# A change to a kernel

A Trainium2 kernel in Tile for eight cores. Each change is traced through the code before it is run; then its result is given, and at the end why.

## The inputs

From the reference program:

~~~python
kernel_name = 'mk_decoder_postln_d1_seqx_r2_06634d'
~~~

The reference program's inputs, by name, type and shape, before any split over the cores:

~~~text
x: bfloat16 [8, 512, 512]
ctx_2048: bfloat16 [8, 512, 1024]
mask_BxS2_fk1: bfloat16 [8, 512]
L0_attn_pos: bfloat16 [1023, 1, 512]
L0_attn_in_proj_weight: bfloat16 [1536, 512]
L0_attn_in_proj_bias: bfloat16 [1536]
L0_attn_pos_proj_weight: bfloat16 [512, 512]
L0_attn_pos_proj_bias: bfloat16 [512]
L0_attn_out_proj_weight: bfloat16 [512, 512]
L0_attn_out_proj_bias: bfloat16 [512]
L0_attn_r_w_bias: bfloat16 [16, 32]
L0_attn_r_r_bias: bfloat16 [16, 32]
L0_xattn_W_src: bfloat16 [1024, 1024]
L0_xattn_b_src: bfloat16 [1024]
L0_xattn_W_tgt: bfloat16 [512, 512]
L0_xattn_b_tgt: bfloat16 [512]
L0_xattn_W_out: bfloat16 [512, 1024]
L0_xattn_b_out: bfloat16 [512]
L0_ffn_w1: bfloat16 [2048, 512]
L0_ffn_b1: bfloat16 [2048]
L0_ffn_w2: bfloat16 [512, 2048]
L0_ffn_b2: bfloat16 [512]
~~~

## The kernel

This version passes the check below.

~~~python
import numpy as np
import ml_dtypes
import concourse.bass as bass
from concourse import mybir
F32 = mybir.dt.float32
BF = mybir.dt.bfloat16
F16 = mybir.dt.float16
ALU = mybir.AluOpType
ACT = mybir.ActivationFunctionType
AX = mybir.AxisListType
ALL8 = ("core_a", "core_b", "hbm")
GROUPS = [list(range(8))]
def input_shard_spec():
    return {
        "x": (None, ALL8, None),
        "ctx_2048": (ALL8, None, None),
        "mask_BxS2_fk1": (ALL8, None),
        "L0_attn_pos_proj_bias": (ALL8,),
        "L0_attn_pos_proj_weight": (ALL8, None),
        "L0_attn_out_proj_weight": (ALL8, None),
        "L0_xattn_W_src": (ALL8, None),
        "L0_xattn_W_tgt": (ALL8, None),
        "L0_xattn_W_out": (ALL8, None),
        "L0_ffn_w1": (ALL8, None),
        "L0_ffn_w2": (None, ALL8),
    }
def _consts():
    bf = ml_dtypes.bfloat16
    ident = np.eye(128, dtype=np.float32).astype(bf)
    rel = np.zeros((128, 4, 4, 4, 8), np.float32)
    for hg in range(4):
        for h4 in range(4):
            for j in range(8):
                rel[hg * 32 + h4 * 8 + j, h4, hg, :, j] = 1.0
    ind = np.zeros((128, 128), np.float32)
    for q in range(128):
        ind[(q % 32) // 8, q] = 1.0
    neg = np.zeros((128, 16, 4, 8), np.float32)
    for p in range(4):
        neg[p] = -1e30
        neg[p, :, p, :] = 0.0
    bm = np.zeros((128, 32), np.float32)
    for h4 in range(4):
        bm[32 * h4 : 32 * h4 + 32, 8 * h4 : 8 * h4 + 8] = 1.0
    bo = np.zeros((128, 4, 8), np.float32)
    for m in range(4):
        bo[0:64, m, 2 * m] = 1.0
        bo[64:128, m, 2 * m + 1] = 1.0
    rest = np.concatenate([ind, bm, rel.reshape(128, 512), neg.reshape(128, 512), bo.reshape(128, 32)], axis=1)
    return ident, rest.astype(bf)
def kernel(tc, ins, outs):
    nc = tc.nc
    out = outs[0]
    c_ident, c_rest = _consts()
    d_ident = nc.inline_tensor(c_ident, name="c_ident")
    d_rest = nc.inline_tensor(c_rest, name="c_rest")
    from contextlib import ExitStack
    with ExitStack() as es:
        P = es.enter_context(tc.sbuf_pool(name="persist", bufs=1))
        W2 = es.enter_context(tc.sbuf_pool(name="work2", bufs=2))
        W4 = es.enter_context(tc.sbuf_pool(name="work4", bufs=4))
        PS = es.enter_context(tc.psum_pool(name="ps", bufs=3))
        PB = es.enter_context(tc.psum_pool(name="pb", bufs=2))
        PT = es.enter_context(tc.psum_pool(name="pt", bufs=1))
        def psb(name="ps"):
            return PS.tile([128, 512], F32, name=name, tag="ps")
        def psc(name="st", dt=F32):
            return PB.tile([128, 2, 512], dt, name=name, tag="st")
        one1 = P.tile([1, 128], BF, name="one1")
        nc.vector.memset(one1[:], 1.0)
        one8 = P.tile([8, 1], BF, name="one8")
        nc.vector.memset(one8[:], 1.0)
        mhalf = P.tile([128, 1], F32, name="mhalf")
        nc.vector.memset(mhalf[:], -0.5)
        warm = P.tile([1, 1], F32, name="warm")
        nc.scalar.activation(warm[:], mhalf[0:1, :], ACT.Exp)
        ident = P.tile([128, 128], BF, name="ident")
        nc.sync.dma_start(out=ident[:], in_=d_ident[:, :])
        xn = P.tile([128, 4, 512], BF, name="xn", tag="t5")
        natI = P.tile([128, 12, 512], BF, name="natI", tag="gA")
        wi = ins["L0_attn_in_proj_weight"]
        def load_i(c):
            nc.sync.dma_start(
                out=natI[:, 4 * c : 4 * c + 4, :],
                in_=wi[512 * c : 512 * c + 512, :].rearrange("(m p) e -> p m e", p=128),
            )
        for i in range(4):
            nc.sync.dma_start(
                out=xn[:, i, :],
                in_=ins["x"][:, 16 * i : 16 * i + 16, :].rearrange("t s e -> s t e"),
            )
        natP = P.tile([64, 512], BF, name="natP", tag="np")
        nc.scalar.dma_start(out=natP[:], in_=ins["L0_attn_pos_proj_weight"][:, :])
        posn = P.tile([16, 512], BF, name="posn")
        nc.scalar.dma_start(out=posn[0:15, :], in_=ins["L0_attn_pos"][0:15, :, :].rearrange("r o e -> r (o e)"))
        load_i(0)
        load_i(1)
        brow = P.tile([64, 128], BF, name="brow")
        def bload(r0, n, src, eng=None):
            (eng or nc.sync).dma_start(out=brow[r0 : r0 + n, :], in_=src.rearrange("(c p) -> c p", p=128))
        bload(0, 8, ins["L0_attn_in_proj_bias"][0:1024], nc.scalar)
        bload(8, 4, ins["L0_attn_r_w_bias"][:, :].rearrange("h d -> (h d)"), nc.scalar)
        bload(12, 4, ins["L0_attn_r_r_bias"][:, :].rearrange("h d -> (h d)"), nc.scalar)
        for k in range(2):
            nc.scalar.dma_start(
                out=brow[16:17, 64 * k : 64 * k + 64],
                in_=ins["L0_attn_pos_proj_bias"][:].rearrange("(o p) -> o p", o=1),
            )
        rows = P.tile([1, 4, 512], BF, name="rows")
        def rload(k, src, eng):
            eng.dma_start(out=rows[:, k, :], in_=src.rearrange("(o p) -> o p", o=1))
        rload(0, ins["L0_attn_in_proj_bias"][1024:1536], nc.scalar)
        natS = P.tile([128, 1024], BF, name="natS", tag="u4")
        nc.sync.dma_start(out=natS[:], in_=ins["L0_xattn_W_src"][:, :])
        load_i(2)
        crest = P.tile([128, 1216], BF, name="crest")
        nc.sync.dma_start(out=crest[:], in_=d_rest[:, :])
        cind = crest[:, 0:128]
        cbm = crest[:, 128:160]
        crel = crest[:, 160:672].rearrange("p (r c) -> p r c", r=4)
        cneg = crest[:, 672:1184]
        cbo = crest[:, 1184:1216].rearrange("p (m h) -> p m h", m=4)
        natW = P.tile([128, 3072], BF, name="natW", tag="t6")
        natC = natW[:, 0:512]
        nc.sync.dma_start(out=natC[0:64, :], in_=ins["L0_attn_out_proj_weight"][:, :])
        nc.sync.dma_start(out=natC[64:128, :], in_=ins["L0_xattn_W_tgt"][:, :])
        ctxn = P.tile([128, 4, 1024], BF, name="ctxn", tag="gC")
        nc.sync.dma_start(out=ctxn[:], in_=ins["ctx_2048"][0, :, :].rearrange("(i p) f -> p i f", p=128))
        natD = natW[:, 512:1024]
        nc.sync.dma_start(out=natD[0:64, :], in_=ins["L0_xattn_W_out"][:, 0:512])
        nc.sync.dma_start(out=natD[64:128, :], in_=ins["L0_xattn_W_out"][:, 512:1024])
        nat1 = natW[:, 1024:2048].rearrange("p (a e) -> p a e", a=2)
        nc.sync.dma_start(out=nat1, in_=ins["L0_ffn_w1"][:, :].rearrange("(a p) e -> p a e", p=128))
        nat2 = natW[:, 2048:3072].rearrange("p (d h) -> p d h", d=4)
        nc.sync.dma_start(out=nat2, in_=ins["L0_ffn_w2"][:, :].rearrange("(d p) h -> p d h", p=128))
        brow2 = P.tile([64, 128], BF, name="brow2")
        def bload2(r0, n, src):
            nc.sync.dma_start(out=brow2[r0 : r0 + n, :], in_=src.rearrange("(c p) -> c p", p=128))
        bload2(0, 4, ins["L0_xattn_b_src"][0:512])
        bload2(4, 4, ins["L0_xattn_b_tgt"][:])
        bload2(8, 16, ins["L0_ffn_b1"][:])
        bload2(24, 4, ins["mask_BxS2_fk1"][0, :])
        rload(1, ins["L0_attn_out_proj_bias"][:], nc.sync)
        rload(2, ins["L0_xattn_b_src"][512:1024], nc.sync)
        rload(3, ins["L0_xattn_b_out"][:], nc.sync)
        maskb = P.tile([128, 512], BF, name="maskb")
        nc.sync.dma_start(out=maskb[:], in_=ins["mask_BxS2_fk1"][0, :].partition_broadcast(128))
        b2b = P.tile([128, 512], BF, name="b2b")
        nc.sync.dma_start(out=b2b[:], in_=ins["L0_ffn_b2"][:].partition_broadcast(128))
        flip = [0]
        def evac(dst, src):
            flip[0] ^= 1
            if flip[0]:
                nc.vector.tensor_copy(dst, src)
            else:
                nc.scalar.copy(dst, src)
        def tp(blocks, kind="tp"):
            pool = {"tp": PT, "st": PB, "ps": PS}[kind]
            t = pool.tile([128, len(blocks), 128], BF, name="t_" + kind, tag=kind)
            for k, b in enumerate(blocks):
                n = b.shape[0]
                nc.tensor.transpose(t[:, k, 0:n], b, ident[0:n, 0:n])
            return t
        wI = P.tile([128, 4, 1536], BF, name="wI", tag="gB")
        xT = P.tile([128, 4, 512], BF, name="xT")
        def in_t(m, kind):
            t = tp([natI[:, m, 128 * e : 128 * e + 128] for e in range(4)], kind)
            evac(wI[:, :, 128 * m : 128 * m + 128], t[:])
        for i in range(4):
            t = tp([xn[:, i, 128 * e : 128 * e + 128] for e in range(4)], ("ps", "st")[i % 2])
            evac(xT[:, :, 128 * i : 128 * i + 128], t[:])
        bt_ps = PT.tile([128, 17], BF, name="bt_ps", tag="tp")
        nc.tensor.transpose(bt_ps[:, 0:17], brow[0:17, :], ident[0:17, 0:17])
        bT = P.tile([128, 17], F32, name="bT")
        nc.vector.tensor_copy(bT[:], bt_ps[:])
        bqw = P.tile([128, 4], F32, name="bqw")
        nc.vector.tensor_tensor(bqw[:], bT[:, 0:4], bT[:, 8:12], ALU.add)
        bqr = P.tile([128, 4], F32, name="bqr")
        nc.vector.tensor_tensor(bqr[:], bT[:, 0:4], bT[:, 12:16], ALU.add)
        for m in range(4):
            in_t(m, ("ps", "st")[m % 2])
        posT = P.tile([128, 4, 16], BF, name="posT")
        t = tp([posn[0:15, 128 * e : 128 * e + 128] for e in range(4)])
        nc.vector.tensor_copy(posT[:, :, 0:15], t[:, :, 0:15])
        sP = P.tile([128, 4, 2, 64], BF, name="sP")
        t = tp([natP[:, 128 * e : 128 * e + 128] for e in range(4)])
        nc.vector.tensor_copy(sP[:, :, 0, :], t[:, :, 0:64])
        nc.scalar.copy(sP[:, :, 1, :], t[:, :, 0:64])
        pps = PS.tile([128, 16], F32, name="pps", tag="ps")
        for e in range(4):
            nc.tensor.matmul(pps[:, 0:15], sP[:, e, :, :].rearrange("p a f -> p (a f)"), posT[:, e, 0:15], start=(e == 0), stop=(e == 3))
        pmine = P.tile([128, 16], BF, name="pmine")
        nc.vector.memset(pmine[:], 0.0)
        nc.vector.tensor_scalar(pmine[:, 0:15], pps[:, 0:15], bT[:, 16:17], None, ALU.add)
        pall = P.tile([128, 8, 16], BF, name="pall")
        with tc.collective(replica_groups=GROUPS, shared_outs=[pall[:]], sems=1) as cc:
            inc = cc.remote_dma_broadcast_einops(pall[:], pmine[:], remote_sem=cc.sems[0], repeat="R p f -> S p R f")
            cc.wait_inc(cc.sems[0], inc, acquire=[pall[:]])
        qq = P.tile([128, 2, 4, 512], BF, name="qq", tag="qq")
        qT = qq[:, 0, :, :]
        qrT = qq[:, 1, :, :]
        kT = P.tile([128, 4, 512], BF, name="kT", tag="t1")
        vS = P.tile([128, 4, 512], BF, name="vS", tag="t2")
        for m in range(4):
            ps = psb()
            for e in range(4):
                nc.tensor.matmul(ps[:], wI[:, e, 128 * m : 128 * m + 128], xT[:, e, :], start=(e == 0), stop=(e == 3))
            nc.scalar.activation(qT[:, m, :], ps[:], ACT.Identity, bias=bqw[:, m : m + 1])
            nc.vector.tensor_scalar(qrT[:, m, :], ps[:], bqr[:, m : m + 1], None, ALU.add)
        sSrc = P.tile([128, 8, 128], BF, name="sSrc", tag="u0")
        sO = P.tile([128, 4, 64], BF, name="sO")
        sT = P.tile([128, 4, 64], BF, name="sT")
        sD = P.tile([128, 4, 128], BF, name="sD", tag="u3")
        s1 = P.tile([128, 4, 256], BF, name="s1", tag="u1")
        s2 = P.tile([128, 2, 512], F16, name="s2", tag="u2")
        wSrc = P.tile([128, 8, 8, 128], BF, name="wSrc", tag="gW")
        wO = P.tile([128, 8, 4, 64], BF, name="wO")
        wT = P.tile([128, 4, 8, 64], BF, name="wT")
        wD = P.tile([128, 8, 4, 128], BF, name="wD")
        w1 = P.tile([128, 8, 4, 256], BF, name="w1")
        w2 = P.tile([128, 8, 2, 512], F16, name="w2")
        t = tp([natS[:, 128 * f : 128 * f + 128] for f in range(8)], "st")
        nc.vector.tensor_copy(sSrc[:, 0:4, :], t[:, 0:4, :])
        nc.scalar.copy(sSrc[:, 4:8, :], t[:, 4:8, :])
        for m in range(4, 8):
            in_t(m, ("ps", "st")[m % 2])
        for m in range(4):
            ps = psb()
            for e in range(4):
                nc.tensor.matmul(ps[:], wI[:, e, 512 + 128 * m : 512 + 128 * m + 128], xT[:, e, :], start=(e == 0), stop=(e == 3))
            nc.scalar.activation(kT[:, m, :], ps[:], ACT.Identity, bias=bT[:, 4 + m : 5 + m])
        t = tp([natC[:, 128 * f : 128 * f + 128] for f in range(4)] + [natD[:, 128 * f : 128 * f + 128] for f in range(4)], "st")
        nc.vector.tensor_copy(sO[:], t[:, 0:4, 0:64])
        nc.vector.tensor_copy(sT[:], t[:, 0:4, 64:128])
        nc.scalar.copy(sD[:], t[:, 4:8, :])
        with tc.collective(
            replica_groups=GROUPS,
            shared_outs=[wSrc[:], wO[:], wT[:], wD[:]],
            sems=4,
        ) as cc:
            sends = [
                (wSrc, sSrc, "R p e f -> S p R e f"),
                (wO, sO, "R p e f -> S p R e f"),
                (wT, sT, "R p e f -> S p e R f"),
                (wD, sD, "R p e f -> S p R e f"),
            ]
            incs = []
            for k, (d, s, pat) in enumerate(sends):
                incs.append(cc.remote_dma_broadcast_einops(d[:], s[:], remote_sem=cc.sems[k], repeat=pat))
            for k, (d, s, pat) in enumerate(sends):
                cc.wait_inc(cc.sems[k], incs[k], acquire=[d[:]])
        bt2 = PT.tile([128, 28], BF, name="bt2", tag="tp")
        nc.tensor.transpose(bt2[:], brow2[0:28, :], ident[0:28, 0:28])
        bU = P.tile([128, 28], F32, name="bU")
        nc.vector.tensor_copy(bU[:], bt2[:])
        maskp = bU[:, 24:28]
        cT = P.tile([128, 8, 512], BF, name="cT", tag="gD")
        for i in range(4):
            t = tp([ctxn[:, i, 128 * f : 128 * f + 128] for f in range(8)], "ps")
            nc.vector.tensor_copy(cT[:, 0:4, 128 * i : 128 * i + 128], t[:, 0:4, :])
            nc.scalar.copy(cT[:, 4:8, 128 * i : 128 * i + 128], t[:, 4:8, :])
        psb15 = P.tile([128, 4, 15], BF, name="psb15")
        pbd = P.tile([128, 8, 4, 4, 8], BF, name="pbd")
        pav = pall[:].rearrange("p (g a) f -> p g a f", a=2)
        for a in range(2):
            nc.vector.tensor_copy(psb15[64 * a : 64 * a + 64, :, :], pav[64 * a : 64 * a + 64, :, a, 0:15])
        for i in range(8):
            nc.vector.tensor_tensor(
                pbd[:, i, :, :, :],
                psb15[:, :, 7 - i : 15 - i].unsqueeze(2).to_broadcast([128, 4, 4, 8]),
                cbm.rearrange("p (h j) -> p h j", h=4).unsqueeze(1).to_broadcast([128, 4, 4, 8]),
                ALU.mult,
            )
        hps = psb("hps")
        hv = hps[:].rearrange("p (s t) -> p t s", t=8)
        for hg in range(4):
            qv = qrT[:, hg, :].rearrange("p (s t) -> p t s", t=8)
            for i in range(8):
                nc.tensor.matmul(
                    hv[32 * hg : 32 * hg + 32, i, :], pbd[:, i, hg, :, :].rearrange("p h j -> p (h j)"), qv[:, i, :], start=True, stop=True
                )
        hsb = P.tile([128, 512], BF, name="hsb")
        nc.vector.tensor_copy(hsb[:], hps[:])
        ctxT = P.tile([128, 4, 512], BF, name="ctxT", tag="t3")
        scale1 = float(1.0 / np.sqrt(32.0))
        pT = P.tile([128, 4, 512], BF, name="pT", tag="t4")
        for rr in range(2):
            st = psc("sps")
            for r in (2 * rr, 2 * rr + 1):
                sp = st[:, r % 2, :]
                nc.tensor.matmul(sp, cind, cneg, start=True, stop=False, skip_group_check=True)
                for i in range(4):
                    nc.tensor.matmul(
                        sp[:, 128 * i : 128 * i + 128], hsb[:, 128 * i : 128 * i + 128], crel[:, r, :],
                        start=False, stop=False, skip_group_check=True,
                    )
                for i in range(4):
                    for hg in range(4):
                        for j in range(4):
                            tok = slice(128 * i + 32 * j, 128 * i + 32 * j + 32)
                            co = 128 * i + 32 * hg
                            nc.tensor.matmul(
                                sp[32 * j : 32 * j + 32, co : co + 32],
                                qT[32 * r : 32 * r + 32, hg, tok], kT[32 * r : 32 * r + 32, hg, tok],
                                start=False, stop=True, skip_group_check=True,
                                tile_position=(32 * r, 32 * j),
                            )
            for r in (2 * rr, 2 * rr + 1):
                s3 = st[:, r % 2, :].rearrange("p (g k) -> p g k", k=32)
                mx = W2.tile([128, 16], F32, name="mx")
                nc.vector.tensor_reduce(mx[:], s3, AX.X, ALU.max)
                d = W4.tile([128, 16, 32], F32, name="dsub", tag="f0")
                nc.vector.tensor_tensor(d[:], s3, mx[:].unsqueeze(2).to_broadcast([128, 16, 32]), ALU.subtract)
                ex = W2.tile([128, 16, 32], F32, name="ex", tag="ex")
                nc.scalar.activation(ex[:], d[:], ACT.Exp, scale=scale1)
                sm = W2.tile([128, 16], F32, name="sm")
                nc.vector.tensor_reduce(sm[:], ex[:], AX.X, ALU.add)
                rs = W2.tile([128, 16], F32, name="rs")
                nc.vector.reciprocal(rs[:], sm[:])
                pn = W4.tile([128, 16, 32], BF, name="pn", tag="h0")
                eng = nc.gpsimd if r < 2 else nc.vector
                eng.tensor_tensor(pn[:], ex[:], rs[:].unsqueeze(2).to_broadcast([128, 16, 32]), ALU.mult)
                nc.vector.transpose(pT[:, r, :], pn[:].rearrange("p g k -> p (g k)"))
        for m in range(8, 12):
            in_t(m, "ps")
        for i in range(4):
            ps = psb()
            nc.tensor.matmul(ps[:], one1[:], rows[:, 0, :], start=True, stop=False)
            for e in range(4):
                nc.tensor.matmul(ps[:], xT[:, e, 128 * i : 128 * i + 128], wI[:, e, 1024:1536], start=False, stop=(e == 3))
            nc.scalar.copy(vS[:, i, :], ps[:])
        KT = P.tile([128, 4, 512], BF, name="KT", tag="KT")
        def k_proj(m):
            ps = psb()
            for f in range(8):
                nc.tensor.matmul(ps[:], wSrc[:, m, f, :], cT[:, f, :], start=(f == 0), stop=(f == 7))
            nc.vector.scalar_tensor_tensor(KT[:, m, :], ps[:], bU[:, m : m + 1], maskb[:], ALU.add, ALU.mult)
        k_proj(0)
        k_proj(1)
        negm = P.tile([128, 512], BF, name="negm")
        nc.vector.tensor_scalar(negm[:], maskb[:], 0.0, -1e30, ALU.is_equal, ALU.mult)
        V = P.tile([128, 4, 8, 65], BF, name="V")
        nc.vector.tensor_scalar(
            V[:, :, :, 64], maskp.unsqueeze(2).to_broadcast([128, 4, 8]), 0.0, None, ALU.not_equal
        )
        def v_proj(i):
            ps = psb()
            nc.tensor.matmul(ps[:], one1[:], rows[:, 2, :], start=True, stop=False)
            for f in range(8):
                nc.tensor.matmul(ps[:], cT[:, f, 128 * i : 128 * i + 128], wSrc[:, 4:8, f, :], start=False, stop=(f == 7))
            nc.scalar.activation(
                V[:, i, :, 0:64], ps[:].rearrange("p (h d) -> p h d", h=8), ACT.Copy, scale=maskp[:, i : i + 1]
            )
        def head_norms(t, name):
            nps = psb()
            for m in range(4):
                sq = W4.tile([128, 512], BF, name="sq", tag="h0")
                nc.gpsimd.tensor_tensor(sq[:], t[:, m, :], t[:, m, :], ALU.mult)
                nc.tensor.matmul(nps[0:8, :], cbo[:, m, :], sq[:], start=(m == 0), stop=(m == 3))
            mxn = P.tile([8, 1], F32, name=name)
            nc.vector.tensor_reduce(mxn[:], nps[0:8, :], AX.X, ALU.max)
            return mxn
        ops = [psc("ops") for _ in range(2)]
        for r in range(4):
            for i in range(4):
                for hg in range(4):
                    for j in range(4):
                        co = 128 * i + 32 * hg
                        ho = 128 * hg + 32 * r
                        nc.tensor.matmul(
                            ops[j // 2][32 * r : 32 * r + 32, j % 2, co : co + 32],
                            vS[32 * j : 32 * j + 32, i, ho : ho + 32],
                            pT[32 * j : 32 * j + 32, r, co : co + 32],
                            start=True, stop=True, skip_group_check=True,
                            tile_position=(32 * j, 32 * r),
                        )
        for j in range(4):
            evac(
                ctxT[:].rearrange("p g (i j q) -> p j i g q", i=4, j=4)[:, j, :, :, :],
                ops[j // 2][:, j % 2, :].rearrange("p (i g q) -> p i g q", i=4, g=4),
            )
        def layernorm(r, dst, act=False):
            st = W4.tile([128, 6], F32, name="st")
            nc.vector.bn_stats(st[:], r)
            mv = W4.tile([128, 2], F32, name="mv")
            nc.vector.bn_aggr(mv[:], st[:])
            rstd = W4.tile([128, 1], F32, name="rstd")
            ve = W4.tile([128, 1], F32, name="ve")
            nc.vector.tensor_scalar(ve[:], mv[:, 1:2], 1e-5, None, ALU.add)
            nc.gpsimd.tensor_tensor(rstd[:], ve[:], mhalf[:], ALU.pow)
            if act:
                nmr = W4.tile([128, 1], F32, name="nmr")
                nc.vector.scalar_tensor_tensor(nmr[:], mv[:, 0:1], -1.0, rstd[:], ALU.mult, ALU.mult)
                nc.scalar.activation(dst, r, ACT.Identity, bias=nmr[:], scale=rstd[:])
            else:
                nc.vector.tensor_scalar(dst, r, mv[:, 0:1], rstd[:], ALU.subtract, ALU.mult)
        sA = P.tile([128, 8, 4, 64], BF, name="sA", tag="t5")
        xA = P.tile([128, 4, 8, 64], BF, name="xA", tag="xA")
        for i in range(4):
            ps = psb()
            nc.tensor.matmul(ps[:], one1[:], rows[:, 1, :], start=True, stop=False, skip_group_check=True)
            for e in range(4):
                nc.tensor.matmul(
                    ps[:, 128 * e : 128 * e + 128], xT[:, e, 128 * i : 128 * i + 128], ident[:],
                    start=False, stop=False, skip_group_check=True,
                )
            for e in range(4):
                nc.tensor.matmul(ps[:], ctxT[:, e, 128 * i : 128 * i + 128], wO[:, :, e, :], start=False, stop=(e == 3), skip_group_check=True)
            if i == 2:
                k_proj(2)
                k_proj(3)
            x1 = W4.tile([128, 512], BF, name="x1", tag="h0")
            layernorm(ps[:], x1[:], act=(i % 2 == 1))
            t = tp([x1[:, 128 * e : 128 * e + 128] for e in range(4)], "st")
            evac(
                sA[:, :, :, 16 * i : 16 * i + 16],
                t[:].rearrange("p e (s t) -> p t e s", t=8),
            )
        for i in range(4):
            v_proj(i)
        with tc.collective(replica_groups=GROUPS, shared_outs=[xA[:]], sems=1) as cc:
            inc = cc.remote_dma_broadcast_einops(xA[:], sA[:], remote_sem=cc.sems[0], rearrange="R p S e f -> S p e R f")
            cc.wait_inc(cc.sems[0], inc, acquire=[xA[:]])
        t = tp([nat1[:, a, 128 * e : 128 * e + 128] for e in range(4) for a in range(2)])
        s1v = s1[:].rearrange("p e (a f) -> p (e a) f", a=2)
        nc.vector.tensor_scalar(s1v[:, 0:4, :], t[:, 0:4, :], 256.0, None, ALU.mult)
        nc.scalar.activation(s1v[:, 4:8, :], t[:, 4:8, :], ACT.Copy, scale=256.0)
        n2 = natW[:, 2048:3072]
        m2 = P.tile([128, 1024], F32, name="m2", tag="t3")
        ss2 = P.tile([128, 1024], F32, name="ss2", tag="t4")
        q2 = P.tile([128, 4, 256], F16, name="q2", tag="u4")
        nc.vector.scalar_tensor_tensor(ss2[:], n2, -1.0, n2, ALU.mult, ALU.max)
        nc.vector.tensor_scalar(m2[:], ss2[:], 1.5 * 2.0**-6, 2.0**28, ALU.max, ALU.mult)
        nc.vector.scalar_tensor_tensor(ss2[:], n2, 256.0, m2[:], ALU.mult, ALU.add)
        nc.vector.tensor_tensor(q2[:].rearrange("p d h -> p (d h)"), m2[:], ss2[:], ALU.subtract)
        ident16 = P.tile([128, 128], F16, name="ident16")
        nc.vector.tensor_copy(ident16[:], ident[:])
        t = PS.tile([128, 8, 128], F16, name="tp2", tag="ps")
        for a in range(2):
            for d in range(4):
                nc.tensor.transpose(t[:, a * 4 + d, :], q2[:, d, 128 * a : 128 * a + 128], ident16[:])
        nc.vector.tensor_copy(s2[:, 0, :], t[:, 0:4, :].rearrange("p a b -> p (a b)"))
        nc.scalar.copy(s2[:, 1, :], t[:, 4:8, :].rearrange("p a b -> p (a b)"))
        with tc.collective(replica_groups=GROUPS, shared_outs=[w1[:], w2[:]], sems=2) as cc:
            incs = [
                cc.remote_dma_broadcast_einops(d[:], sh[:], remote_sem=cc.sems[k], repeat="R p e f -> S p R e f")
                for k, (d, sh) in enumerate(((w1, s1), (w2, s2)))
            ]
            cc.wait_inc(cc.sems[0], incs[0], acquire=[w1[:]])
            cc.wait_inc(cc.sems[1], incs[1], acquire=[w2[:]])
        QT = P.tile([128, 4, 512], BF, name="QT", tag="t6")
        for m in range(4):
            ps = psb()
            for e in range(4):
                nc.tensor.matmul(ps[:], wT[:, e, 2 * m : 2 * m + 2, :].rearrange("p r f -> p (r f)"), xA[:, e, :, :], start=(e == 0), stop=(e == 3))
            nc.vector.scalar_tensor_tensor(QT[:, m, :], ps[:], bU[:, 4 + m : 5 + m], maskb[:], ALU.add, ALU.mult)
        nk = head_norms(KT, "nk")
        nq = head_norms(QT, "nq")
        okh = P.tile([8, 1], BF, name="okh")
        pr = P.tile([8, 1], F32, name="pr")
        nc.vector.tensor_tensor(pr[:], nq[:], nk[:], ALU.mult)
        nc.vector.tensor_scalar(okh[:], pr[:], 230400.0, None, ALU.is_le)
        okp = psb("okp")
        nc.tensor.matmul(okp[0:1, 0:1], okh[:], one8[:], start=True, stop=True)
        oki = P.tile([1, 1], mybir.dt.int32, name="oki")
        nc.vector.tensor_copy(oki[:], okp[0:1, 0:1])
        upd = P.tile([128, 4, 512], BF, name="upd", tag="t2")
        for half in range(2):
            if half == 1:
                okr = nc.values_load(oki[0:1, 0:1], min_val=0, max_val=8)
            for m in range(4):
                pts = []
                for kk in range(2):
                    st = psc()
                    for k in range(2):
                        kt = 2 * kk + k
                        for a in range(2):
                            hp = slice(64 * a, 64 * a + 64)
                            nc.tensor.matmul(
                                st[:, a, 256 * k : 256 * k + 256], KT[hp, m, 128 * kt : 128 * kt + 128],
                                QT[hp, m, 256 * half : 256 * half + 256], start=True, stop=True, skip_group_check=True,
                            )
                    pt = W4.tile([128, 2, 2, 256], BF, name="pt", tag="pt")
                    nc.scalar.activation(pt[:].rearrange("p a k q -> p a (k q)"), st[:], ACT.Exp, scale=0.125)
                    pts.append(pt)
                av = PS.tile([128, 2, 2, 65], F32, name="av", tag="ps")
                first = True
                for kt in range(4):
                    for a in range(2):
                        for q in range(2):
                            nc.tensor.matmul(
                                av[:, a, q, :], pts[kt // 2][:, a, kt % 2, 128 * q : 128 * q + 128], V[:, kt, 2 * m + a, :],
                                start=first, stop=(kt == 3), skip_group_check=True,
                            )
                            first = False
                rs = W2.tile([128, 2, 2], F32, name="rs2")
                nc.vector.reciprocal(rs[:], av[:, :, :, 64])
                nc.vector.tensor_tensor(
                    upd[:, 2 * half : 2 * half + 2, 128 * m : 128 * m + 128].rearrange("p q (a d) -> p a q d", a=2),
                    av[:, :, :, 0:64], rs[:].unsqueeze(3).to_broadcast([128, 2, 2, 64]), ALU.mult,
                )
        with tc.If(okr < 8):
            for i in range(4):
                ups = psb("ups")
                sums = W2.tile([128, 8], F32, name="sums")
                for hh in range(4):
                    ss = psc()
                    pes = []
                    for a in range(2):
                        h = 2 * hh + a
                        hp = slice(64 * a, 64 * a + 64)
                        nc.tensor.matmul(ss[:, a, :], QT[hp, hh, 128 * i : 128 * i + 128], KT[hp, hh, :], start=True, stop=True)
                        sm_ = W4.tile([128, 512], F32, name="smask", tag="f0")
                        nmx = W4.tile([128, 1], F32, name="nmx")
                        nc.vector.tensor_tensor_reduce(
                            sm_[:], ss[:, a, :], negm[:], -0.125, 3e38, ALU.add, ALU.min, nmx[:]
                        )
                        pe = W4.tile([128, 512], BF, name="pe", tag="h0")
                        nc.scalar.activation(pe[:], sm_[:], ACT.Exp, bias=nmx[:], scale=-1.0, accum_out=sums[:, h : h + 1])
                        pes.append(pe)
                    t = tp([pe[:, 128 * k : 128 * k + 128] for pe in pes for k in range(4)])
                    pet = W4.tile([128, 8, 128], BF, name="pet", tag="pt")
                    evac(pet[:], t[:])
                    for a in range(2):
                        h = 2 * hh + a
                        for k in range(4):
                            nc.tensor.matmul(
                                ups[:, 64 * h : 64 * h + 64], pet[:, 4 * a + k, :], V[:, k, h, 0:64],
                                start=(k == 0), stop=(k == 3), skip_group_check=True,
                            )
                rs = W2.tile([128, 8], F32, name="rs3")
                nc.vector.reciprocal(rs[:], sums[:])
                nc.vector.tensor_tensor(
                    upd[:, i, :].rearrange("p (h d) -> p h d", h=8), ups[:].rearrange("p (h d) -> p h d", h=8),
                    rs[:].unsqueeze(2).to_broadcast([128, 8, 64]), ALU.mult,
                )
        updT = P.tile([128, 4, 512], BF, name="updT", tag="t1")
        x2 = P.tile([128, 4, 512], BF, name="x2", tag="t3")
        x2T = P.tile([128, 4, 512], BF, name="x2T", tag="t4")
        for i in range(4):
            t = tp([upd[:, i, 128 * e : 128 * e + 128] for e in range(4)])
            evac(updT[:, :, 128 * i : 128 * i + 128], t[:])
            ps = psb()
            nc.tensor.matmul(ps[:], one1[:], rows[:, 3, :], start=True, stop=False, skip_group_check=True)
            for e in range(4):
                x1t = xA[:, e, 2 * i : 2 * i + 2, :].rearrange("p r f -> p (r f)")
                nc.tensor.matmul(ps[:], x1t, wD[:, :, e, 0:64], start=False, stop=False, skip_group_check=True)
                nc.tensor.matmul(ps[:, 128 * e : 128 * e + 128], x1t, ident[:], start=False, stop=False, skip_group_check=True)
            for e in range(4):
                nc.tensor.matmul(ps[:], updT[:, e, 128 * i : 128 * i + 128], wD[:, :, e, 64:128], start=False, stop=(e == 3), skip_group_check=True)
            layernorm(ps[:], x2[:, i, :], act=True)
            t = tp([x2[:, i, 128 * e : 128 * e + 128] for e in range(4)])
            evac(x2T[:, :, 128 * i : 128 * i + 128], t[:])
        b1a = P.tile([128, 16], F32, name="b1a")
        nc.vector.tensor_scalar(b1a[:], bU[:, 8:24], 256.0, None, ALU.mult)
        b1b = P.tile([128, 16], F32, name="b1b")
        nc.vector.tensor_scalar(b1b[:], bU[:, 8:24], 2.0**28, None, ALU.mult)
        b2q = P.tile([128, 512], F16, name="b2q", tag="np")
        nc.vector.tensor_copy(b2q[:], b2b[:])
        hq = P.tile([128, 16, 512], F16, name="hq", tag="gW")
        for half in range(2):
            tk = slice(256 * half, 256 * half + 256)
            for c4 in range(4):
                st = psc("f1")
                ra = P.tile([128, 2, 512], F32, name=f"ra{c4}", tag=("t5", "t6")[c4 % 2])
                rb = P.tile([128, 2, 512], F32, name=f"rb{c4}", tag=("qq", "KT")[c4 % 2])
                for b in range(4):
                    c = 4 * c4 + b
                    sl = (slice(None), b // 2, slice(256 * (b % 2), 256 * (b % 2) + 256))
                    for e in range(4):
                        nc.tensor.matmul(
                            st[sl], w1[:, c // 2, e, 128 * (c % 2) : 128 * (c % 2) + 128], x2T[:, e, tk],
                            start=(e == 0), stop=(e == 3), skip_group_check=True,
                        )
                    if b % 2:
                        nc.vector.tensor_scalar(ra[sl], st[sl], b1a[:, c : c + 1], 0.0, ALU.add, ALU.max)
                    else:
                        nc.scalar.activation(ra[sl], st[sl], ACT.Relu, bias=b1a[:, c : c + 1])
                    nc.scalar.activation(rb[sl], st[sl], ACT.Relu, bias=b1b[:, c : c + 1], scale=2.0**20)
                nc.vector.scalar_tensor_tensor(ra[:], rb[:], 2.0**22, ra[:], ALU.max, ALU.add)
                nc.vector.scalar_tensor_tensor(
                    hq[:, 4 * c4 : 4 * c4 + 4, tk], rb[:].rearrange("p a (b t) -> p (a b) t", b=2), 2.0**22,
                    ra[:].rearrange("p a (b t) -> p (a b) t", b=2), ALU.max, ALU.subtract,
                )
            for i in (2 * half, 2 * half + 1):
                ps = psb()
                for c in range(16):
                    nc.tensor.matmul(ps[:], hq[:, c, 128 * i : 128 * i + 128], w2[:, c // 2, c % 2, :], start=(c == 0), stop=(c == 15))
                o16 = W4.tile([128, 512], F16, name="o16", tag="h0")
                nc.vector.scalar_tensor_tensor(o16[:], ps[:], 2.0**-16, b2q[:], ALU.mult, ALU.add)
                r3 = W4.tile([128, 512], F32, name="r3", tag="f0")
                nc.vector.tensor_tensor(r3[:], o16[:], x2[:, i, :], ALU.add)
                x3 = P.tile([128, 512], BF, name=f"x3_{i}", tag=f"u{i}")
                layernorm(r3[:], x3[:])
                fin = P.tile([128, 8, 512], BF, name=f"fin{i}", tag=("gA", "gB", "gC", "gD")[i])
                with tc.collective(replica_groups=GROUPS, shared_outs=[fin[:]], sems=1) as cc:
                    inc = cc.remote_dma_broadcast_einops(fin[:], x3[:], remote_sem=cc.sems[0], repeat="R p f -> S p R f")
                    cc.wait_inc(cc.sems[0], inc, acquire=[fin[:]])
                nc.sync.dma_start(out=out[:, 128 * i : 128 * i + 128, :].rearrange("r p f -> p r f"), in_=fin[:])
~~~

## The check

Each version is built for the chip and then run in the instruction-level simulator with its race detector on. The run must end, and the outputs must be finite and agree with the reference within bounds. A version can fail by a data race, a semaphore race, a deadlock, NaN or inf, wrong values, a read of memory that it has not written, or a refusal by the build. The simulator fills memory that was never written with NaN and refuses most reads of bytes that still belong to an earlier tile. Tile gives a tile its slot at its first write; tiles of one tag take their slots in the order in which the code first writes them, while other ready work may be reordered; a deadlock over slots is found when the kernel is built.

## Change 1, to the kernel above

~~~diff
--- before.py
+++ after.py
@@ -80,10 +80,11 @@
         natI = P.tile([128, 12, 512], BF, name="natI", tag="gA")
         wi = ins["L0_attn_in_proj_weight"]
         def load_i(c):
-            nc.sync.dma_start(
-                out=natI[:, 4 * c : 4 * c + 4, :],
-                in_=wi[512 * c : 512 * c + 512, :].rearrange("(m p) e -> p m e", p=128),
-            )
+            for m in (4 * c, 4 * c + 2):
+                nc.sync.dma_start(
+                    out=natI[:, m : m + 2, :],
+                    in_=wi[128 * m : 128 * m + 256, :].rearrange("(m p) e -> p m e", p=128),
+                )
         for i in range(4):
             nc.sync.dma_start(
                 out=xn[:, i, :],
@@ -177,8 +178,21 @@
         nc.vector.tensor_tensor(bqw[:], bT[:, 0:4], bT[:, 8:12], ALU.add)
         bqr = P.tile([128, 4], F32, name="bqr")
         nc.vector.tensor_tensor(bqr[:], bT[:, 0:4], bT[:, 12:16], ALU.add)
+        in_t(0, "ps")
+        in_t(1, "st")
+        qq = P.tile([128, 2, 4, 512], BF, name="qq", tag="qq")
+        qT = qq[:, 0, :, :]
+        qrT = qq[:, 1, :, :]
+        kT = P.tile([128, 4, 512], BF, name="kT", tag="t1")
+        vS = P.tile([128, 4, 512], BF, name="vS", tag="t2")
         for m in range(4):
-            in_t(m, ("ps", "st")[m % 2])
+            if m < 2:
+                in_t(m + 2, "st")
+            ps = psb()
+            for e in range(4):
+                nc.tensor.matmul(ps[:], wI[:, e, 128 * m : 128 * m + 128], xT[:, e, :], start=(e == 0), stop=(e == 3))
+            nc.scalar.activation(qT[:, m, :], ps[:], ACT.Identity, bias=bqw[:, m : m + 1])
+            nc.vector.tensor_scalar(qrT[:, m, :], ps[:], bqr[:, m : m + 1], None, ALU.add)
         posT = P.tile([128, 4, 16], BF, name="posT")
         t = tp([posn[0:15, 128 * e : 128 * e + 128] for e in range(4)])
         nc.vector.tensor_copy(posT[:, :, 0:15], t[:, :, 0:15])
@@ -196,17 +210,6 @@
         with tc.collective(replica_groups=GROUPS, shared_outs=[pall[:]], sems=1) as cc:
             inc = cc.remote_dma_broadcast_einops(pall[:], pmine[:], remote_sem=cc.sems[0], repeat="R p f -> S p R f")
             cc.wait_inc(cc.sems[0], inc, acquire=[pall[:]])
-        qq = P.tile([128, 2, 4, 512], BF, name="qq", tag="qq")
-        qT = qq[:, 0, :, :]
-        qrT = qq[:, 1, :, :]
-        kT = P.tile([128, 4, 512], BF, name="kT", tag="t1")
-        vS = P.tile([128, 4, 512], BF, name="vS", tag="t2")
-        for m in range(4):
-            ps = psb()
-            for e in range(4):
-                nc.tensor.matmul(ps[:], wI[:, e, 128 * m : 128 * m + 128], xT[:, e, :], start=(e == 0), stop=(e == 3))
-            nc.scalar.activation(qT[:, m, :], ps[:], ACT.Identity, bias=bqw[:, m : m + 1])
-            nc.vector.tensor_scalar(qrT[:, m, :], ps[:], bqr[:, m : m + 1], None, ALU.add)
         sSrc = P.tile([128, 8, 128], BF, name="sSrc", tag="u0")
         sO = P.tile([128, 4, 64], BF, name="sO")
         sT = P.tile([128, 4, 64], BF, name="sT")
@@ -249,16 +252,14 @@
                 incs.append(cc.remote_dma_broadcast_einops(d[:], s[:], remote_sem=cc.sems[k], repeat=pat))
             for k, (d, s, pat) in enumerate(sends):
                 cc.wait_inc(cc.sems[k], incs[k], acquire=[d[:]])
-        bt2 = PT.tile([128, 28], BF, name="bt2", tag="tp")
-        nc.tensor.transpose(bt2[:], brow2[0:28, :], ident[0:28, 0:28])
-        bU = P.tile([128, 28], F32, name="bU")
-        nc.vector.tensor_copy(bU[:], bt2[:])
-        maskp = bU[:, 24:28]
-        cT = P.tile([128, 8, 512], BF, name="cT", tag="gD")
+        for m in range(8, 12):
+            in_t(m, "ps")
         for i in range(4):
-            t = tp([ctxn[:, i, 128 * f : 128 * f + 128] for f in range(8)], "ps")
-            nc.vector.tensor_copy(cT[:, 0:4, 128 * i : 128 * i + 128], t[:, 0:4, :])
-            nc.scalar.copy(cT[:, 4:8, 128 * i : 128 * i + 128], t[:, 4:8, :])
+            ps = psb()
+            nc.tensor.matmul(ps[:], one1[:], rows[:, 0, :], start=True, stop=False)
+            for e in range(4):
+                nc.tensor.matmul(ps[:], xT[:, e, 128 * i : 128 * i + 128], wI[:, e, 1024:1536], start=False, stop=(e == 3))
+            nc.scalar.copy(vS[:, i, :], ps[:])
         psb15 = P.tile([128, 4, 15], BF, name="psb15")
         pbd = P.tile([128, 8, 4, 4, 8], BF, name="pbd")
         pav = pall[:].rearrange("p (g a) f -> p g a f", a=2)
@@ -321,14 +322,16 @@
                 eng = nc.gpsimd if r < 2 else nc.vector
                 eng.tensor_tensor(pn[:], ex[:], rs[:].unsqueeze(2).to_broadcast([128, 16, 32]), ALU.mult)
                 nc.vector.transpose(pT[:, r, :], pn[:].rearrange("p g k -> p (g k)"))
-        for m in range(8, 12):
-            in_t(m, "ps")
+        bt2 = PT.tile([128, 28], BF, name="bt2", tag="tp")
+        nc.tensor.transpose(bt2[:], brow2[0:28, :], ident[0:28, 0:28])
+        bU = P.tile([128, 28], F32, name="bU")
+        nc.vector.tensor_copy(bU[:], bt2[:])
+        maskp = bU[:, 24:28]
+        cT = P.tile([128, 8, 512], BF, name="cT", tag="gD")
         for i in range(4):
-            ps = psb()
-            nc.tensor.matmul(ps[:], one1[:], rows[:, 0, :], start=True, stop=False)
-            for e in range(4):
-                nc.tensor.matmul(ps[:], xT[:, e, 128 * i : 128 * i + 128], wI[:, e, 1024:1536], start=False, stop=(e == 3))
-            nc.scalar.copy(vS[:, i, :], ps[:])
+            t = tp([ctxn[:, i, 128 * f : 128 * f + 128] for f in range(8)], "ps")
+            nc.vector.tensor_copy(cT[:, 0:4, 128 * i : 128 * i + 128], t[:, 0:4, :])
+            nc.scalar.copy(cT[:, 4:8, 128 * i : 128 * i + 128], t[:, 4:8, :])
         KT = P.tile([128, 4, 512], BF, name="KT", tag="KT")
         def k_proj(m):
             ps = psb()
@@ -397,7 +400,7 @@
         sA = P.tile([128, 8, 4, 64], BF, name="sA", tag="t5")
         xA = P.tile([128, 4, 8, 64], BF, name="xA", tag="xA")
         for i in range(4):
-            ps = psb()
+            ps = psb() if i < 3 else PT.tile([128, 512], F32, name="o3", tag="tp")
             nc.tensor.matmul(ps[:], one1[:], rows[:, 1, :], start=True, stop=False, skip_group_check=True)
             for e in range(4):
                 nc.tensor.matmul(
@@ -406,9 +409,6 @@
                 )
             for e in range(4):
                 nc.tensor.matmul(ps[:], ctxT[:, e, 128 * i : 128 * i + 128], wO[:, :, e, :], start=False, stop=(e == 3), skip_group_check=True)
-            if i == 2:
-                k_proj(2)
-                k_proj(3)
             x1 = W4.tile([128, 512], BF, name="x1", tag="h0")
             layernorm(ps[:], x1[:], act=(i % 2 == 1))
             t = tp([x1[:, 128 * e : 128 * e + 128] for e in range(4)], "st")
@@ -416,6 +416,8 @@
                 sA[:, :, :, 16 * i : 16 * i + 16],
                 t[:].rearrange("p e (s t) -> p t e s", t=8),
             )
+        k_proj(2)
+        k_proj(3)
         for i in range(4):
             v_proj(i)
         with tc.collective(replica_groups=GROUPS, shared_outs=[xA[:]], sems=1) as cc:
@@ -448,27 +450,29 @@
             ]
             cc.wait_inc(cc.sems[0], incs[0], acquire=[w1[:]])
             cc.wait_inc(cc.sems[1], incs[1], acquire=[w2[:]])
+        nk = head_norms(KT, "nk")
         QT = P.tile([128, 4, 512], BF, name="QT", tag="t6")
-        for m in range(4):
+        def q_proj(m):
             ps = psb()
             for e in range(4):
                 nc.tensor.matmul(ps[:], wT[:, e, 2 * m : 2 * m + 2, :].rearrange("p r f -> p (r f)"), xA[:, e, :, :], start=(e == 0), stop=(e == 3))
             nc.vector.scalar_tensor_tensor(QT[:, m, :], ps[:], bU[:, 4 + m : 5 + m], maskb[:], ALU.add, ALU.mult)
-        nk = head_norms(KT, "nk")
-        nq = head_norms(QT, "nq")
-        okh = P.tile([8, 1], BF, name="okh")
-        pr = P.tile([8, 1], F32, name="pr")
-        nc.vector.tensor_tensor(pr[:], nq[:], nk[:], ALU.mult)
-        nc.vector.tensor_scalar(okh[:], pr[:], 230400.0, None, ALU.is_le)
-        okp = psb("okp")
-        nc.tensor.matmul(okp[0:1, 0:1], okh[:], one8[:], start=True, stop=True)
-        oki = P.tile([1, 1], mybir.dt.int32, name="oki")
-        nc.vector.tensor_copy(oki[:], okp[0:1, 0:1])
         upd = P.tile([128, 4, 512], BF, name="upd", tag="t2")
         for half in range(2):
             if half == 1:
+                nq = head_norms(QT, "nq")
+                okh = P.tile([8, 1], BF, name="okh")
+                pr = P.tile([8, 1], F32, name="pr")
+                nc.vector.tensor_tensor(pr[:], nq[:], nk[:], ALU.mult)
+                nc.vector.tensor_scalar(okh[:], pr[:], 230400.0, None, ALU.is_le)
+                okp = psb("okp")
+                nc.tensor.matmul(okp[0:1, 0:1], okh[:], one8[:], start=True, stop=True)
+                oki = P.tile([1, 1], mybir.dt.int32, name="oki")
+                nc.vector.tensor_copy(oki[:], okp[0:1, 0:1])
                 okr = nc.values_load(oki[0:1, 0:1], min_val=0, max_val=8)
             for m in range(4):
+                if half == 0:
+                    q_proj(m)
                 pts = []
                 for kk in range(2):
                     st = psc()
@@ -483,7 +487,7 @@
                     pt = W4.tile([128, 2, 2, 256], BF, name="pt", tag="pt")
                     nc.scalar.activation(pt[:].rearrange("p a k q -> p a (k q)"), st[:], ACT.Exp, scale=0.125)
                     pts.append(pt)
-                av = PS.tile([128, 2, 2, 65], F32, name="av", tag="ps")
+                av = PT.tile([128, 2, 2, 65], F32, name="av", tag="tp")
                 first = True
                 for kt in range(4):
                     for a in range(2):
@@ -499,7 +503,16 @@
                     upd[:, 2 * half : 2 * half + 2, 128 * m : 128 * m + 128].rearrange("p q (a d) -> p a q d", a=2),
                     av[:, :, :, 0:64], rs[:].unsqueeze(3).to_broadcast([128, 2, 2, 64]), ALU.mult,
                 )
-        with tc.If(okr < 8):
+        def out_x1(i):
+            ps = psb("wo")
+            nc.tensor.matmul(ps[:], one1[:], rows[:, 3, :], start=True, stop=False, skip_group_check=True)
+            for e in range(4):
+                x1t = xA[:, e, 2 * i : 2 * i + 2, :].rearrange("p r f -> p (r f)")
+                nc.tensor.matmul(ps[:], x1t, wD[:, :, e, 0:64], start=False, stop=False, skip_group_check=True)
+                nc.tensor.matmul(ps[:, 128 * e : 128 * e + 128], x1t, ident[:], start=False, stop=False, skip_group_check=True)
+            return ps
+        wos = [out_x1(0), out_x1(1)]
+        with tc.If(okr < 8, preferred_fallthrough_block=False):
             for i in range(4):
                 ups = psb("ups")
                 sums = W2.tile([128, 8], F32, name="sums")
@@ -538,14 +551,9 @@
         x2 = P.tile([128, 4, 512], BF, name="x2", tag="t3")
         x2T = P.tile([128, 4, 512], BF, name="x2T", tag="t4")
         for i in range(4):
-            t = tp([upd[:, i, 128 * e : 128 * e + 128] for e in range(4)])
+            t = tp([upd[:, i, 128 * e : 128 * e + 128] for e in range(4)], "st")
             evac(updT[:, :, 128 * i : 128 * i + 128], t[:])
-            ps = psb()
-            nc.tensor.matmul(ps[:], one1[:], rows[:, 3, :], start=True, stop=False, skip_group_check=True)
-            for e in range(4):
-                x1t = xA[:, e, 2 * i : 2 * i + 2, :].rearrange("p r f -> p (r f)")
-                nc.tensor.matmul(ps[:], x1t, wD[:, :, e, 0:64], start=False, stop=False, skip_group_check=True)
-                nc.tensor.matmul(ps[:, 128 * e : 128 * e + 128], x1t, ident[:], start=False, stop=False, skip_group_check=True)
+            ps = wos[i] if i < 2 else out_x1(i)
             for e in range(4):
                 nc.tensor.matmul(ps[:], updT[:, e, 128 * i : 128 * i + 128], wD[:, :, e, 64:128], start=False, stop=(e == 3), skip_group_check=True)
             layernorm(ps[:], x2[:, i, :], act=True)
~~~

### Trace

1. The hunks in order:
- `load_i` splits each 4-block load of `natI` into two 2-block loads on the sync queue.
- The q section: `qq`, `kT`, `vS` and the q projections move ahead of the `posT`/`pall` part, interleaved with `in_t(0..3)`; tags "ps", "st", "qq".
- After the `wSrc` collective, the `bt2`/`bU`/`cT` block is replaced by `in_t(8..11)` and the `vS` projection; `bt2`/`bU`/`cT` move behind the self-attention softmax.
- The fourth out-projection accumulator becomes `o3` in PT, tag "tp".
- `k_proj(2)`, `k_proj(3)` move behind that loop.
- `nk` moves ahead of `QT`; `q_proj(m)` runs inside half 0; `nq`, `okh`, `okp`, `oki` move to the start of half 1.
- `av` moves from "ps" to "tp".
- `out_x1(0)` and `out_x1(1)` are issued before the `If`, holding two "ps" slots; the `If` gets `preferred_fallthrough_block=False`.
- The `upd` transposes use "st" instead of "tp".

2. Does the split load cover the same rows? For c=0: m=0 reads `wi[0:256]` into `natI[:, 0:2]`, and m=2 reads `wi[256:512]` into blocks 2 and 3. For c=1: rows 512:768 and 768:1024. For c=2: m=8 gives 1024:1280, m=10 gives 1280:1536. Each side is p by 2 by 512, so all 12 blocks are filled exactly once.

3. Does each q projection find its weights? `in_t(0,"ps")` and `in_t(1,"st")` come before the loop. Trip m=0 calls `in_t(2,"st")` and then reads `wI[:, e, 0:128]`, block 0. Trip 1 calls `in_t(3,"st")` and reads block 1. Trips 2 and 3 read blocks 2 and 3, written in trips 0 and 1. `xT`, `bqw` and `bqr` are all written above. `qq` is the first user of its tag (`rb` in the FFN is the later one), so an earlier first write cannot meet an older tile. The later `in_t(4..7)` still precede the `kT` loop. An `in_t` tile is 4x128 bf16, 1 KiB, inside either slot size.

4. Moved V projection: `in_t(8..11)` writes `wI[:, :, 1024:1536]`, and the four `vS` groups then read `wI[:, e, 1024:1536]`, `rows[:, 0, :]` (loaded on the scalar queue) and `one1`. All have writers above. `vS` is first on tag "t2"; `upd` comes later, after the `ops` matmuls that read `vS`. The "ps" tiles end at `evac` or `scalar.copy`, before `hps` needs one of the three slots.

5. Is `bU`, `maskp` or `cT` read before its new place? Between the old and new places stand `psb15`, `pbd`, `hps`, `hsb` and the softmax. They read `pall`, `cbm`, `qrT`, `cind`, `cneg`, `crel`, `qT` and `kT`, and none of the moved names. The first readers are `k_proj(0)` (`bU[:, m : m + 1]`, `cT`) and the `V` mask column (`maskp`), both below. `cT` in tag "gD" precedes `fin3`. Its eight-block bf16 transpose tile is 2 KiB, one bank.

6. `o3` and "tp". `[128, 512]` F32 is 2048 bytes, one bank, so PSUM stays 3 + 2x2 + 1 = 8 banks. Order of first writes on "tp" here: `bt2`, `o3`, the `nat1` transposes, `av` and so on. `o3` ends at `layernorm(ps[:], ...)`, whose `bn_stats` and final `scalar.activation` (i=3, `act` true) need no "tp" tile; the `x1` transposes go to "st". So nothing `o3` needs waits behind it on its own tag. Its first matmul has `start=True` over all 512 columns, which clears bits left by whatever used the bank, and the later ones add.

7. "st" in that loop: `ops` takes both slots, and both are read by the four `evac`s into `ctxT`. The out-projection reads `ctxT`, so the "st" transposes come after the slots can be released. `k_proj(2)` and `(3)` after the loop still write `KT[:, 2:4]` before `nk` and before the scores.

8. `QT` and "t6": the earlier tile is `natW`, last read by the `nat1` transposes and by `n2` in the two quantising lines. These are above the first `q_proj`. `nk` uses "ps" and "h0" only, and `KT` is complete. In half 0, trip m runs `q_proj(m)`, then reads `QT[hp, m, 0:256]`; at m=0 only block 0 exists and only block 0 is read. At half 1 all four blocks are written, so `head_norms(QT, "nq")` reads a full `QT`. `okr` is loaded from `oki` after its `tensor_copy`, and the only use is the `If`, below.

9. `av` in "tp": 2x2x65x4 = 1040 bytes, one bank. `start=first` only on the first matmul clears the whole bank; the other three (a, q) groups, on disjoint columns, find clear bits and overwrite, then add for kt=1..3. This matches what the Trainium skill's PSUM page gives for several groups in one bank. With one slot, trip m+1 waits for the reciprocal and multiply of trip m, which need only `rs2` and `upd`. `pts` uses two of four "pt" slots per trip and is freed by the `av` matmuls. The chain moves forward, only more serially.

10. Can the `If` deadlock with two "ps" slots held? `wos[0]` and `wos[1]` are first written before it: `rows[:, 3]`, `xA` and `wD` are all available then. Their three-slot ring had `av` users removed, and `okp` and `nps` are read by then. Inside, `ups` needs one "ps" slot; four trips reuse it, each `ups` ending at its `tensor_tensor` into `upd`. `ss` uses "st" and the transposes "tp"; neither is held from outside. After the `If`, `out_x1(2)` takes the slot `ups` had, and `out_x1(3)` takes the slot of `wos[0]`, freed by layernorm of i=0. No tile waits on a later one.

11. Is the open sum safe over the `If`? `wos[0]`, `wos[1]` and `ups` are three different banks, so a `start` in `ups`, clearing a whole bank × quadrants, cannot touch the partial sums. The final matmuls use `start=False` on the same tile. If the branch is not taken, the same holds. Which transposes precede: `upd` is read after both writers, the halves and the branch.

12. `x1t`, `wD[:, :, e, 0:64]` and `ident` in `out_x1` are the same operands as before, and bias, residual and both projection halves are each added once. The "st" tiles for `upd` transposes are 1 KiB in 4 KiB slots; `x2` transposes stay in "tp" and release through `evac`.

13. The keyword `preferred_fallthrough_block=False`: the `If` signature is not printed. It names a layout preference of the branch, and the condition `okr < 8` is unchanged; no fault follows from printed lines.

14. Engine flips in `evac`: both engines may read PSUM and write SBUF bf16. No GpSimd instruction gains a PSUM operand: `head_norms` squares `KT`/`QT` from SBUF.

15. Weighing: the riskiest new access is holding `wos` open in two "ps" slots across the `If`. It is closed by `ups = psb("ups")` needing one slot and by `start=True` in a separate bank. The remaining doubt is the unseen `If` keyword. The forecast is that the version passes.

Verdict before the run: it passes the check (chance of passing: 88 in 100).

### Result

The version deadlocked.

~~~text
concourse.bass_interp.DeadlockException: Deadlock detected!
Tile ups_1735 (needed by I-1734, BassTileConditionalBlock from kernel.py::515) is waiting for a slot of tag 'ps' of pool 'ps' (bufs=3); only 2 of that tag's slots are held (by wo_1714, wo_1724), but this control-flow block can't start until as many are free as its body uses.
If the tiles on a line above must be live at the same time, raise bufs= for their tag or give some of them another tag.
Core 0, ins I-2271, InstMatmult from kernel.py::163 deadlocked waiting for instruction I-1867, InstTensorTensor from kernel.py::546 to complete in instruction I-2271
Core 0, ins I-2271, InstMatmult from kernel.py::163 deadlocked waiting for instruction I-2233, InstMatmult from kernel.py::525 to start in instruction I-2271
Core 0, ins I-2272, InstMatmult from kernel.py::163 deadlocked waiting for instruction I-1867, InstTensorTensor from kernel.py::546 to complete in instruction I-2272
Core 0, ins I-2272, InstMatmult from kernel.py::163 deadlocked waiting for instruction I-2233, InstMatmult from kernel.py::525 to start in instruction I-2272
Core 0, ins I-2272, InstMatmult from kernel.py::163 deadlocked waiting for instruction I-2271, InstMatmult from kernel.py::163 to start in instruction I-2272
Core 0, ins I-2273, InstMatmult from kernel.py::163 deadlocked waiting for instruction I-2272, InstMatmult from kernel.py::163 to start in instruction I-2273
Core 0, ins I-2274, InstMatmult from kernel.py::163 deadlocked waiting for instruction I-1867, InstTenso
~~~

## Trying a fix

The message says that `ups_1735`, needed by the conditional block I-1734, waits for a slot of tag 'ps' (bufs=3), while `wo_1714` and `wo_1724` hold two, and that the block cannot start until as many slots are free as its body uses. `wos = [out_x1(0), out_x1(1)]` set this off: both sums stay open until their last matmuls after the `If`, leaving 3 - 2 = 1 slot. The body calls `ups = psb("ups")` in each of four trips, so it likely claims all three slots at entry. The block waits for sums that end only behind it. The matmul lines are followers; the last one is cut. A repair that keeps both early sums must bring the body down to one slot. One `ups` tile for all trips does so; PSUM's eight banks leave no room for larger `bufs`. The body's other tags have no outside holder.

~~~diff
--- before.py
+++ after.py
@@ -514,6 +514,6 @@
         wos = [out_x1(0), out_x1(1)]
         with tc.If(okr < 8, preferred_fallthrough_block=False):
+            ups = psb("ups")
             for i in range(4):
-                ups = psb("ups")
                 sums = W2.tile([128, 8], F32, name="sums")
                 for hh in range(4):
~~~

The body now names one 'ps' tile, and one slot is free beside the two held sums, so the block can start. Each trip rewrites all eight 64-column groups with `start=(k == 0)`, after the previous trip's multiply has read them, an order that Tile keeps within one tile. Afterwards `out_x1(2)` takes the slot of `ups`. Bank use stays at eight. The remaining risk is a later fault that the deadlock hid. Chance of passing: 88 in 100.

The patched version passed the check.

The pass confirms that one `ups` tile lets the block start beside both open sums; the patched version was not run on a chip. The patch cures the fault for the check and keeps every hunk of the change. In return each trip's `ups` matmuls must wait for the previous trip's multiply, which reads the same tile; the reciprocal touches only `sums` and `rs`, but that multiply needs its result. That the body had claimed all three slots remains a likelihood: the message prints no count, and the runs show only more than one.

## Why change 1 failed

The rule that decides is the message's own: a conditional block starts only when as many slots of a tag are free as its body uses. It is scheduled as one unit, so slots freed inside it do not help it to start. The two held slots are released only after matmuls behind the block that read `updT`, which is made from `upd`, which the block writes; that closes the cycle.

Before the change no "ps" tile was open across the `If`: the output projection took its `ps = psb()` after the join. The same four `ups` calls therefore found all three slots free.

On a chip. The build stops while the instructions are being ordered, so no program exists and nothing reaches a chip.

The trace in hindsight. Step 10 went wrong. It said "Inside, `ups` needs one "ps" slot; four trips reuse it", assuming that the block may start with one slot and recycle it inside, as straight code would. Its closing line, "No tile waits on a later one", is false for the same reason. How a conditional block gets its slots was not checked. The printed code shows four `psb("ups")` calls in the unrolled body, two "ps" tiles live across the block, and `bufs=3`.

Step 15 named the right place as the riskiest and closed it with the same wrong claim. Step 13 left its doubt on `preferred_fallthrough_block=False`, which the patched version keeps.

To carry over. When a change keeps a tile live across a Tile `If`, compare the slots of that tag that the body uses with those left free. Where the body does not itself use the held tile, as here, the block starts only when that many are free, and the held tile's release may depend on the block itself. The number of slots used is not the number of `tile()` calls: before the change, and with no slot held, the body's four `ups` tiles started with `bufs=3`.
